# A change to a kernel

A Trainium2 kernel in raw Bass. Each change is traced through the code before it is run; then its result is given, and at the end why.

## The inputs

From the reference program:

~~~python
kernel_name = 'mk_xattn_ffn_d1_seqx_r8_b68cb5'
~~~

The reference program's inputs, by name, type and shape:

~~~text
x: float32 [8, 256, 128]
ctx_1024: float32 [8, 256, 128]
L0_xattn_W_Q: float32 [128, 128]
L0_xattn_W_K: float32 [128, 128]
L0_xattn_W_V: float32 [128, 128]
L0_xattn_W_O: float32 [128, 128]
L0_ffn_Wr: float32 [128, 8]
L0_ffn_br: float32 [8]
L0_ffn_W1: float32 [8, 128, 256]
L0_ffn_b1: float32 [8, 256]
L0_ffn_W2: float32 [8, 256, 128]
L0_ffn_b2: float32 [8, 128]
~~~

## The kernel

This version passes the check below. Parts that the changes do not touch are left out, as marked.

~~~python
from contextlib import ExitStack
import concourse.bass as bass
from concourse import mybir
F32 = mybir.dt.float32
F32R = mybir.dt.float32r
BF16 = mybir.dt.bfloat16
U32 = mybir.dt.uint32
I32 = mybir.dt.int32
ALU = mybir.AluOpType
ACT = mybir.ActivationFunctionType
AX = mybir.AxisListType
# ... lines 12 to 20 stand in the diff
    H, DH = 8, D // 8
    E = br.shape[0]
    HID = 2 * D
    TT = S // P
    NT = B * TT
    HC = HID // P
    PAIRS = H // 2
    UNITS = TT * TT
    HQ = H * P
    BANK = 512
# ... lines 31 to 35 left out
    group_of = {b: g for g, members in enumerate(GROUPS) for b in members}
    region = [len(members) * S for members in GROUPS]
    tiles = [2 * len(members) * TT + E - 1 for members in GROUPS]
    first_tile = [sum(tiles[:g]) for g in range(len(GROUPS))]
    MAXT = -(-max(tiles) // 4) * 4
    BUFS, Y_BUFS, H_BUFS = 6, 6, 3
    with ExitStack() as stack:
        def sb(name, shape, dt=F32):
            return stack.enter_context(nc.sbuf_tensor(name, shape, dt))
        def ps(name, shape, dt=F32):
            return stack.enter_context(nc.psum_tensor(name, shape, dt))
        def sem(name):
            return stack.enter_context(nc.semaphore(name))
        ident = sb("ident", [P, P])
        neg_ident = sb("neg_ident", [P, P], F32R)
# ... lines 51 to 56 stand in the diff
        e_row = [sb(f"e_row{g}", [P, E]) for g in range(len(GROUPS))]
        neg_half = sb("neg_half", [P, 2 * B])
        fill = sb("fill", [P, ROW])
        w_qkvo = sb("w_qkvo", [P, 4, D])
# ... lines 61 to 68 left out
        ln1_neg = sb("ln1_neg", [P, NT])
        ln1_off = sb("ln1_off", [P, NT])
        minus_one = sb("minus_one", [P, NT])
        xn = sb("xn", [P, 3, TT, D])
        xnT = sb("xnT", [P, S])
        q_parts = sb("q_parts", [P, 2, S], F32R)
# ... lines 75 to 81 stand in the diff
        e_sb = sb("e_sb", [P, UNITS, HQ])
        half_sum = sb("half_sum", [P, HQ // 2])
# ... lines 84 to 87 left out
        attn = sb("attn", [P, 2, TT, H, S])
        headsT = sb("headsT", [P, S])
        x1 = sb("x1", [P, NT, D])
        ln2_stats = sb("ln2_stats", [P, TT, 6])
        ln2_mv = sb("ln2_mv", [P, TT, 2])
        ln2_var = sb("ln2_var", [P, TT])
# ... lines 94 to 111 stand in the diff
        count = sb("count", [P, E])
        past_k = sb("past_k", [P, E, E])
# ... lines 114 to 146 left out
        post_ps = ps("post_ps", [P, BANK])
# ... lines 148 to 160 left out
        k_done, k_hi_made, k_lo_made = sem("k_done"), sem("k_hi_made"), sem("k_lo_made")
        q_spilled, k_spilled, k_spilled2 = sem("q_spilled"), sem("k_spilled"), sem("k_spilled2")
        k_stack_in, q_stack_in = [sem("k_stack_in0"), sem("k_stack_in1")], [sem("q_stack_in0"), sem("q_stack_in1")]
        v_done, v_taken = sem("v_done"), sem("v_taken")
        scores_done, max_made, shifted, exp_made = (
            sem("scores_done"), sem("max_made"), sem("shifted"), sem("exp_made"))
        sum_step = sem("sum_step")
        sum_made = [sem(f"sum_made{u}") for u in range(UNITS)]
# ... lines 169 to 174 stand in the diff
            sem("ln1_off_step"), sem("ln1_off_made"), sem("ln2_off_made"))
        k_low_done, q_low_done = sem("k_low_done"), sem("q_low_done")
        x1T_done, x1T_taken, logits_done, logits_made = (
            sem("x1T_done"), sem("x1T_taken"), sem("logits_done"), sem("logits_made"))
        router_step, chosen_made, rank_done, slot_made, slot_step, pos_made = (
            sem("router_step"), sem("chosen_made"), sem("rank_done"), sem("slot_made"), sem("slot_step"), sem("pos_made"))
        gap_made, count_made, table_step, where_done, where_made = (
            sem("gap_made"), sem("count_made"), sem("table_step"), sem("where_done"), sem("where_made"))
        table_made, dup_step, skip_made = sem("table_made"), sem("dup_step"), sem("skip_made")
        filled = [sem(f"filled{g}") for g in range(len(GROUPS))]
# ... lines 185 to 187 left out
        xg_done, xgT_taken, h_done, relu_made, y_done, ids_made, y_made = (
# ... lines 189 to 193 left out
        def wait(eng, semaphore, n):
            if n > 0:
                eng.wait_ge(semaphore, n)
        def group_end(b):
            return b == GROUPS[group_of[b]][-1]
# ... lines 199 to 201 left out
        def last_of_group(n):
            g, at = group_at(n)
            return first_tile[g] + tiles[g] - 1
        def steps_before(i):
            return sum(FFN_STEPS.get(j, 0) for j in range(i))
# ... lines 207 to 223 stand in the diff
            return h_ps[:, 0:P] if b < EARLY else e_rcp[:, u, :]
        def hidden(n):
            if roomy(n) and n % 2:
# ... lines 227 to 232 left out
        def y_ps(n):
            if roomy(n) and n % 2:
                return score_ps[:, 0, BANK:BANK + P]
            return xy_ps[:, 0:P]
        SLOTS = UNITS * B
        PERIODS = B + 2
        def pool_sums(n):
# ... lines 240 to 246 stand in the diff
        def _(sp):
            def spill_k(b):
                sp.wait_ge(k_hi_made, b + 1)
                sp.wait_ge(k_lo_made, b + 1)
                for part, spilled in enumerate((k_spilled, k_spilled2)):
                    src = k_parts[:, part, :].bitcast(F32).unsqueeze(1).to_broadcast([P, 2, S])
# ... lines 253 to 311 left out
            def copy_rows(b):
                sp.wait_ge(x1n_made, b + 1)
# ... lines 314 to 320 stand in the diff
                        spill_k(b + 2)
                    if u == 2:
                        load_k_stack(b + 2)
# ... lines 324 to 330 stand in the diff
                for m in range(loads_before(n), loads_before(n + 1)):
                    load_tile(m)
# ... lines 333 to 348 left out
            spill_q(1)
            load_k_stack(1)
# ... lines 351 to 357 stand in the diff
            for b in GROUPS[0]:
                load_y(b)
            for n in range(tiles[0] + 8, sum(tiles)):
                load_tile(n)
            for b in GROUPS[0]:
# ... lines 363 to 370 left out
        def _(pe):
# ... lines 372 to 387 left out
            def transpose_xn(b):
# ... lines 389 to 391 left out
                for t in range(TT):
                    mm = nc.tensor.transpose(kv_ps[:, t * P:(t + 1) * P], xn[:, b % 3, t, :], ident[:])
# ... lines 394 to 397 left out
            def project_v(b):
                pe.wait_ge(q_hi_made, max(b + 1, 2))
                pe.wait_ge(q_lo_made, max(b + 1, 2))
                wait(pe, v_taken, b)
                for t in range(TT):
                    mm = nc.tensor.matmul(kv_ps[:, t * P:(t + 1) * P], ctxT[:, b, t * P:(t + 1) * P],
                                          w_qkvo[:, 2, :], start=True, stop=True)
                mm.then_inc(v_done, 1)
            def scores(b, u):
                n, kt, qt = UNITS * b + u, u // TT, u % TT
# ... lines 408 to 411 left out
                for j in range(PAIRS):
                    mm = nc.tensor.matmul(
# ... lines 414 to 417 left out
            def subtract_max(b, u):
                pe.wait_ge(max_made, UNITS * b + u + 1)
                m4 = shift_m[:, u % 2, :].unsqueeze(1).to_broadcast([P, BANK // P, P])
                for half in range(2):
                    mm = nc.tensor.matmul(score_ps[:, u % 2, half * BANK:(half + 1) * BANK], neg_ident[:], m4,
                                          start=False, stop=True, skip_group_check=True)
                mm.then_inc(shifted, 1)
            def head_sum(b, u):
                if not 0 <= b < B or sum_by(b, u) != "pe":
# ... lines 427 to 432 stand in the diff
                mm.then_inc(sum_made[u], 1)
            def attend_values(b):
                pe.wait_ge(attn_made, UNITS * (b + 1))
                pe.wait_ge(v_taken, b + 1)
                wait(pe, slot_made, b)
                if b and group_end(b - 1):
                    pe.wait_ge(count_made, group_of[b - 1] + 1)
                for odd in range(2):
# ... lines 441 to 447 stand in the diff
            def project_out(b):
                pe.wait_ge(heads_taken, b + 1)
                for t in range(TT):
                    mm = nc.tensor.matmul(post_ps[:, t * P:(t + 1) * P], headsT[:, t * P:(t + 1) * P],
                                          w_qkvo[:, 3, :], start=True, stop=True)
                mm.then_inc(wo_done, 1)
            def transpose_x1(b):
                pe.wait_ge(x1_made, b + 1)
                pe.wait_ge(x1n_made, b + 1)
                for t in range(TT):
                    mm = nc.tensor.transpose(post_ps[:, t * P:(t + 1) * P], xrow[:, TT * b + t, 0, 0:D], ident[:])
                mm.then_inc(x1T_done, 1)
            def route(b):
                if b == 0:
                    pe.wait_ge(small_in, 32)
                pe.wait_ge(x1T_taken, b + 1)
                for t in range(TT):
                    mm = nc.tensor.matmul(post_ps[:, t * E:(t + 1) * E], x1T[:, t * P:(t + 1) * P], wr_sb[:],
                                          start=True, stop=True)
                mm.then_inc(logits_done, 1)
            def rank(b):
                g = group_of[b]
                if b == 0:
                    pe.wait_ge(pool_made, 1)
                pe.wait_ge(chosen_made, b + 1)
                at, head = TT * b, TT * GROUPS[g][0]
                nc.tensor.matmul(post_ps[:, 32:32 + TT * E], before[:], chosen[:, at:at + TT, :].rearrange("p t e -> p (t e)"),
                                 start=True, stop=False, skip_group_check=True)
                for t in range(head, at):
                    nc.tensor.matmul(post_ps[:, 32:32 + TT * E], ones[:], chosen[:, t:t + 1, :].to_broadcast([P, TT, E]),
                                     start=False, stop=False, skip_group_check=True)
                nc.tensor.matmul(post_ps[:, 32 + E:32 + 2 * E], ones[:], chosen[:, at, :], start=False, stop=True,
                                 skip_group_check=True).then_inc(rank_done, 1)
                if group_end(b):
                    pe.wait_ge(slot_made, b + 1)
                    for t in range(head, at + TT):
                        mm = nc.tensor.matmul(post_ps[:, 64:64 + E], ones[:], chosen[:, t, :], start=(t == head),
                                              stop=(t == at + TT - 1), skip_group_check=True)
                    mm.then_inc(rank_done, 1)
# ... lines 487 to 509 left out
            def expert_up(n):
                pe.wait_ge(wb_in[n % BUFS], 16 * (n // BUFS + 1))
                pe.wait_ge(xgT_taken, n + 1)
                pe.wait_ge(attn_made, UNITS * EARLY)
                wait(pe, relu_made, n - 1 if roomy(n) and roomy(n - 1) else n)
                for c in range(HC):
                    mm = nc.tensor.matmul(hidden(n)[:, c * P:(c + 1) * P], wb[:, n % BUFS, c * P:(c + 1) * P],
                                          xgT[:, n % 3, :], start=True, stop=True)
                mm.then_inc(h_done, 1)
# ... lines 519 to 525 stand in the diff
                mm.then_inc(y_done, 1)
            def place_table(g):
# ... lines 528 to 530 left out
                for c in range(3):
                    mm = nc.tensor.matmul(table_ps(g)[:, c * MAXT:(c + 1) * MAXT], where_f[:, c:c + 1].to_broadcast([P, P]),
                                          ident[:, 0:MAXT], start=True, stop=True)
                mm.then_inc(where_done, 1)
            def step(k):
                if tile_at(k, 0) is not None:
                    find_experts(tile_at(k, 0))
                    transpose_tile(tile_at(k, 0))
                if tile_at(k, 1) is not None:
                    expert_up(tile_at(k, 1))
                if tile_at(k, 2) is not None:
                    expert_down(tile_at(k, 2))
            def turn(n):
                b, u = divmod(n, UNITS)
                old, done, coming = b - 2, b - 1, b + 2
                if n == TABLE_TURNS[0]:
                    place_table(0)
                elif n == TABLE_TURNS[1]:
                    place_table(1)
                if u == 1:
                    if coming < B:
# ... lines 552 to 566 stand in the diff
                    if coming < B:
                        transpose_xn(coming)
# ... lines 569 to 590 stand in the diff
            project_k(0)
            transpose_xn(0)
# ... lines 593 to 596 left out
            scores(0, 0)
            scores(0, 1)
# ... lines 599 to 605 stand in the diff
        @block.scalar
        def _(act):
            def take(dst, src, done, b, made):
                act.wait_ge(done, b + 1)
                nc.scalar.activation(dst, src, ACT.Copy).then_inc(made, 1)
            def normalise(dst, src, off, rstd, t):
                return nc.scalar.activation(dst, src, ACT.Identity, bias=off[:, t:t + 1], scale=rstd[:, t:t + 1])
            def make_xn(b):
                act.wait_ge(ln1_off_made, 1 if b == 2 else 2)
                wait(act, xnT_done, b - 2)
                for t in range(TT * b, TT * b + TT):
# ... lines 617 to 622 stand in the diff
                op.then_inc(x1n_made, 1)
            def take_k_lo(b):
                act.wait_ge(k_low_done, b - 1)
                nc.scalar.activation(k_parts[:, 1, :], kv_ps[:, 0:S], ACT.Copy).then_inc(k_lo_made, 1)
            def take_q_lo(b):
                act.wait_ge(q_low_done, b - 1)
                nc.scalar.activation(q_parts[:, 1, :], kv_ps[:, 0:S], ACT.Copy).then_inc(q_lo_made, 1)
            def take_k_hi(b):
                wait(act, k_spilled, 16 * b)
                wait(act, k_spilled2, 16 * b)
                take(k_parts[:, 0, :], kv_ps[:, 0:S], k_done, b, k_hi_made)
            def take_xnT(b):
                wait(act, q_done, b)
                take(xnT[:], kv_ps[:, 0:S], xnT_done, b, xnT_taken)
            def take_q_hi(b):
# ... lines 638 to 647 stand in the diff
                act.wait_ge(shifted, n + 1)
                wait(act, attn_made, n - 3)
                nc.scalar.activation(e_sb[:, u, :], score_ps[:, u % 2, :], ACT.Exp, scale=SCALE).then_inc(exp_made, 1)
            def invert_sum(b, u):
# ... lines 652 to 654 left out
                nc.scalar.activation(log_sum[:, u, :], src, ACT.Ln).then_inc(log_made, 1)
# ... lines 656 to 658 left out
            def take_heads(b):
                wait(act, wo_done, b)
                take(headsT[:], post_ps[:, 0:S], av_done, b, heads_taken)
            def take_x1T(b):
                wait(act, logits_done, b)
                take(x1T[:], post_ps[:, 0:S], x1T_done, b, x1T_taken)
# ... lines 665 to 667 left out
            def relu(n):
                act.wait_ge(h_done, n + 1)
                wait(act, y_done, n - H_BUFS + 1)
# ... lines 671 to 674 left out
            def step(k):
                if tile_at(k, 0) is not None:
                    take_xgT(tile_at(k, 0))
# ... lines 678 to 684 stand in the diff
                b, u = divmod(n, UNITS)
# ... lines 686 to 714 stand in the diff
                    if coming < B:
                        take_q_hi(coming)
# ... lines 717 to 723 stand in the diff
            x_rows = x.rearrange("b (t p) d -> p (b t) d", p=P)
# ... lines 725 to 727 left out
            act.dma_start(x_all[:, 2 * TT:NT, :], x_rows[:, 2 * TT:NT, :]).then_inc(x_in, 16)
            act.dma_start(wr_sb[:], wr).then_inc(small_in, 16)
            act.dma_start(br_sb[:], br.unsqueeze(0).to_broadcast([P, E])).then_inc(small_in, 16)
# ... lines 731 to 735 left out
            take_q_hi(1)
# ... lines 737 to 743 stand in the diff
            for k in range(tiles[0] + 2, sum(tiles) + 4):
                step(k)
        @block.vector
        def _(dve):
# ... lines 748 to 763 left out
            def add_residual(b):
                dve.wait_ge(wo_done, b + 1)
                nc.vector.tensor_tensor(x1[:, TT * b:TT * b + TT, :].rearrange("p t d -> p (t d)"), post_ps[:, 0:S],
                                        x_all[:, TT * b:TT * b + TT, :].rearrange("p t d -> p (t d)"),
                                        ALU.add).then_inc(x1_made, 1)
            def ln2(b):
                dve.wait_ge(x1_made, b + 1)
                for t in range(TT):
                    op = nc.vector.bn_stats(ln2_stats[:, t, :], x1[:, TT * b + t, :])
                op.then_inc(ln2_step, 1)
                dve.wait_ge(ln2_step, 2 * b + 1)
                for t in range(TT):
# ... lines 776 to 782 stand in the diff
                dve.wait_ge(q_hi_made, b + 1)
                nc.vector.tensor_tensor(q_parts[:, 1, :], kv_ps[:, 0:S], q_parts[:, 0, :].bitcast(F32),
                                        ALU.subtract).then_inc(q_lo_made, 1)
            def k_lo(b):
                wait(dve, k_spilled2, 16 * b)
                dve.wait_ge(k_hi_made, b + 1)
                nc.vector.tensor_tensor(k_parts[:, 1, :], kv_ps[:, 0:S], k_parts[:, 0, :].bitcast(F32),
                                        ALU.subtract).then_inc(k_lo_made, 1)
# ... lines 791 to 794 left out
            def head_sum(b, u):
                if sum_by(b, u) != "dve":
                    return
                dve.wait_ge(exp_made, UNITS * b + u + 1)
                nc.vector.tensor_reduce(e_sum[:, u, :], e_sb[:, u, :].rearrange("p (h q) -> p q h", h=H),
                                        AX.X, ALU.add).then_inc(sum_made[u], 1)
            def normalize(b, u):
                kt, qt = u // TT, u % TT
                dve.wait_ge(rcp_made, UNITS * b + u + 1)
                if u == 0:
                    wait(dve, av_done, b - 1)
                nc.vector.tensor_tensor(attn[:, b % 2, kt, :, qt * P:(qt + 1) * P],
                                        e_sb[:, u, :].rearrange("p (h q) -> p h q", h=H),
# ... lines 808 to 840 stand in the diff
                nc.vector.tensor_tensor(slot[:], post_ps[:, 32:32 + TT * E].rearrange("p (t e) -> p t e", e=E),
# ... lines 842 to 853 stand in the diff
            def make_table(g):
                steps = iter(range(TABLE_STEPS * g + 1, TABLE_STEPS * (g + 1) + 1))
                def made(op):
                    op.then_inc(table_step, 1)
                    dve.wait_ge(table_step, next(steps))
# ... lines 859 to 889 left out
            def take_table(g):
                dve.wait_ge(where_done, g + 1)
                nc.vector.tensor_copy(where[g][:], table_ps(g)[:, 0:2 * MAXT].rearrange("p (c n) -> p c n", c=2)).then_inc(where_made, 1)
                nc.vector.tensor_scalar(is_dup[:], table_ps(g)[:, 2 * MAXT:3 * MAXT], row_no[:, 0:1], 0.0, ALU.add,
                                        ALU.is_lt).then_inc(dup_step, 1)
                dve.wait_ge(dup_step, g + 1)
                nc.vector.tensor_scalar(skip[g][:], is_dup[:], float(NOWHERE), None, ALU.mult).then_inc(skip_made, 1)
            def give_y(n):
# ... lines 898 to 900 left out
                wait(dve, y_sent[n % Y_BUFS], 16 * (n // Y_BUFS))
                dve.wait_ge(xt_in[n % BUFS], 16 * (n // BUFS + 1))
                nc.vector.tensor_tensor(ids[:, n % Y_BUFS:n % Y_BUFS + 1], xt[:, n % BUFS, D:D + 1].bitcast(U32), skip[g][:, at:at + 1],
                                        ALU.max).then_inc(ids_made, 1)
                dve.wait_ge(y_done, n + 1)
                nc.vector.tensor_tensor(y[:, n % Y_BUFS, :], y_ps(n), wb[:, n % BUFS, B2_AT:B2_AT + D], ALU.add).then_inc(y_made, 1)
            def give_step(k):
                if tile_at(k, 2) is not None:
# ... lines 909 to 914 stand in the diff
                nc.vector.reciprocal(gate1[:, at], gap_exp1[:, at]).then_inc(gate_step, 1)
                dve.wait_ge(gate_step, 2 * g + 2)
                nc.vector.tensor_tensor(gate2[:, at], gate1[:, at], gap_exp[:, at], ALU.mult).then_inc(gates_made, 1)
            def combine(b):
                g = group_of[b]
# ... lines 920 to 929 left out
                for t in range(TT):
                    at = TT * b + t
                    op = nc.vector.scalar_tensor_tensor(out=y_out[:, b % 4, t, :], in0=y_in[:, b % 4, 1, t, :],
                                                        scalar=gate2[:, at:at + 1], in1=with_y1[:, b % 2, t, :],
                                                        op0=ALU.mult, op1=ALU.add)
                op.then_inc(out_made, 1)
            def turn(n):
                b, u = divmod(n, UNITS)
                old, done = b - 2, b - 1
                if 0 < n < SLOTS:
# ... lines 940 to 971 stand in the diff
            ln1(0, TT, 0)
# ... lines 973 to 976 left out
            nc.vector.tensor_scalar(neg_ident[:], ident[:], -1.0, None, ALU.mult).then_inc(neg_ident_made, 1)
# ... lines 978 to 981 left out
            nc.vector.memset(v_pad[:], 0.0).then_inc(v_zeroed, 1)
            q_lo(1)
# ... lines 984 to 990 stand in the diff
            make_gates(0)
            make_gates(1)
            for k, n in enumerate(range(tiles[0] + 8, sum(tiles))):
                if k % 2 == 0 and k // 2 < len(GROUPS[0]):
                    combine(GROUPS[0][k // 2])
# ... lines 996 to 999 left out
        def _(pool):
# ... lines 1001 to 1012 left out
            def head_sum(b, u):
                if sum_by(b, u) != "pool":
                    return
                at = 2 * pool_sums(UNITS * b + u)
                pool.wait_ge(exp_made, UNITS * b + u + 1)
                e = e_sb[:, u, :]
                nc.gpsimd.tensor_tensor(half_sum[:], e[:, 0:HQ // 2], e[:, HQ // 2:HQ], ALU.add).then_inc(sum_step, 1)
                pool.wait_ge(sum_step, at + 1)
                nc.gpsimd.tensor_tensor(quarter_sum[:], half_sum[:, 0:HQ // 4], half_sum[:, HQ // 4:HQ // 2],
                                        ALU.add).then_inc(sum_step, 1)
                pool.wait_ge(sum_step, at + 2)
                nc.gpsimd.tensor_tensor(e_sum[:, u, :], quarter_sum[:, 0:P], quarter_sum[:, P:2 * P],
                                        ALU.add).then_inc(sum_made[u], 1)
            def ln2_end(b):
                pool.wait_ge(ln2_var_made, b + 1)
                wait(pool, x1n_made, b)
                nc.gpsimd.tensor_tensor(ln2_rstd[:], ln2_var[:], neg_half[:, 0:TT], ALU.pow).then_inc(ln2_rstd_made, 1)
# ... lines 1030 to 1045 stand in the diff
            def send_y(n):
                pool.wait_ge(ids_made, n + 1)
                pool.wait_ge(y_made, n + 1)
                nc.gpsimd.indirect_dma_start(
                    ytok, bass.IndirectOffsetOnAxis(ap=ids[:, n % Y_BUFS:n % Y_BUFS + 1], axis=0), y[:, n % Y_BUFS, :], None,
                    bounds_check=2 * B * S - 1, oob_is_err=False).then_inc(y_sent[n % Y_BUFS], 16)
            def send_step(k):
                if tile_at(k, 2) is not None:
# ... lines 1054 to 1070 stand in the diff
            nc.gpsimd.memset(ident[:], 0.0).then_inc(ident_zeroed, 1)
            pool.wait_ge(ident_zeroed, 1)
            nc.gpsimd.affine_select(out=ident[:], in_=ident[:], compare_op=ALU.not_equal, fill=1.0, base=0,
                                    pattern=[[-1, P]], channel_multiplier=1).then_inc(ident_made, 1)
# ... lines 1075 to 1082 left out
            nc.gpsimd.affine_select(out=before[:], in_=ones[:], compare_op=ALU.is_gt, fill=0.0, base=0,
                                    pattern=[[1, P]], channel_multiplier=-1).then_inc(const_step, 1)
            nc.gpsimd.affine_select(out=tri[:], in_=tri[:], compare_op=ALU.is_ge, fill=0.0, base=0,
                                    pattern=[[1, E], [-1, E]], channel_multiplier=0).then_inc(const_step, 1)
            nc.gpsimd.iota(fill[:, D:D + 1].bitcast(I32), pattern=[[0, 1]], base=NOWHERE,
                           channel_multiplier=1).then_inc(const_step, 1)
            ln1_rest(2 * TT, 3 * TT, 2)
            ln1_rest(3 * TT, NT, 3)
            for n in range(2 * B):
                c, b = n // B, n % B
                op = nc.gpsimd.iota(xrow[:, TT * b:TT * b + TT, c, D].bitcast(I32), pattern=[[P, TT]],
                                    base=c * B * S + b * S, channel_multiplier=1)
# ... lines 1095 to 1100 stand in the diff
                nc.gpsimd.iota(e_row[g][:], pattern=[[region[g], E]], base=0, channel_multiplier=0,
                               allow_small_or_imprecise_dtypes=True)
# ... lines 1103 to 1109 stand in the diff
def kernel(x, ctx_1024, L0_xattn_W_Q, L0_xattn_W_K, L0_xattn_W_V, L0_xattn_W_O, L0_ffn_Wr, L0_ffn_br,
           L0_ffn_W1, L0_ffn_b1, L0_ffn_W2, L0_ffn_b2):
# ... lines 1112 to 1114 left out
    E, HID = L0_ffn_b1.shape
# ... lines 1116 to 1141 left out
~~~

## The check

Each version is built for the chip and then run in the instruction-level simulator with its race detector on. The run must end, and the outputs must be finite and agree with the reference within bounds. A version can fail by a data race, a semaphore race, a deadlock, NaN or inf, wrong values, a read of memory that it has not written, or a refusal by the build. The simulator fills memory that was never written with NaN and refuses most reads of bytes that still belong to an earlier tile.

## Change 1, to the kernel above

~~~diff
--- before.py
+++ after.py
@@ -12,9 +12,10 @@
 P = 128
 EPS = 1e-5
 GROUPS = ((0, 1, 2, 3), (4, 5, 6, 7))
-FFN_STEPS = {26: 2, 27: 2, 28: 2, 29: 2, 30: 2, 31: 2, 32: 2, 33: 2, 34: 1, 35: 1, 36: 2, 37: 2, 38: 2, 39: 1}
+FFN_STEPS = {27: 2, 29: 2, 31: 3, 32: 1, 33: 2, 34: 2, 35: 2, 36: 1, 37: 1, 38: 2, 39: 1, 40: 6}
 EARLY = 6
-HEAD_SUMS = (("pe", "pool", "pe", "pool"),) * EARLY + (("pool", "dve", "pool", "dve"),) * 2
+HEAD_SUMS = (("pool", "pe", "pool", "pe"),) * 8
+LATE_NORM = 5
 NOWHERE = 1 << 16
 def build(nc, x, ctx_t, w_attn, wr, br, w_experts, w2_experts, out):
     B, S, D = x.shape
@@ -51,6 +52,7 @@
         before = sb("before", [P, P], BF16)
         ones = sb("ones", [P, P], BF16)
         iota8 = sb("iota8", [P, E])
+        iota8_u = sb("iota8_u", [P, E], U32)
         row_no = sb("row_no", [P, 1])
         tri = sb("tri", [P, E, E])
         at_k = sb("at_k", [P, E])
@@ -75,7 +77,7 @@
         k_parts = sb("k_parts", [P, 2, S], F32R)
         k_stack = sb("k_stack", [P, 2, PAIRS, S], F32R)
         q_stack = sb("q_stack", [P, 2, PAIRS, 2, S], F32R)
-        v_pad = sb("v_pad", [P, 3, TT, H, 32])
+        v_pad = sb("v_pad", [P, 4, TT, H, 32])
         q_scratch = nc.dram_tensor("q_scratch", (2, P, 2, S), F32, kind="Internal").ap()
         k_scratch = nc.dram_tensor("k_scratch", (2, 2, P, 2, S), F32, kind="Internal").ap()
         shift_m = sb("shift_m", [P, 2, P], F32R)
@@ -94,18 +96,17 @@
         ln2_rstd = sb("ln2_rstd", [P, TT])
         ln2_neg = sb("ln2_neg", [P, TT])
         ln2_off = sb("ln2_off", [P, TT])
+        ln2_log = sb("ln2_log", [P, TT])
         xrow = sb("xrow", [P, NT, 2, ROW])
         x1T = sb("x1T", [P, S])
         logits = sb("logits", [P, TT, E])
-        top8 = sb("top8", [P, TT, 8])
+        top8 = sb("top8", [P, NT, 8])
         top8_at = sb("top8_at", [P, TT, 8], U32)
-        top2_at = sb("top2_at", [P, 2, TT])
         gap = sb("gap", [P, NT])
-        onehot = sb("onehot", [P, 2, TT, E])
+        onehot = sb("onehot", [P, 2, TT, E], BF16)
         chosen = sb("chosen", [P, NT, E], BF16)
         slot = sb("slot", [P, TT, E])
         slot_of = sb("slot_of", [P, 2, TT, E])
-        pos_f = sb("pos_f", [P, 2, TT])
         pos = sb("pos", [P, 2, NT], U32)
         xg = [nc.dram_tensor(f"xg{g}", (E * region[g], ROW), F32, kind="Internal").ap() for g in range(len(GROUPS))]
         ytok = nc.dram_tensor("ytok", (2 * B * S, D), F32, kind="Internal").ap()
@@ -169,6 +170,7 @@
         log_made, rcp_made, attn_made = sem("log_made"), sem("rcp_made"), sem("attn_made")
         av_done, heads_taken, wo_done, x1_made = (
             sem("av_done"), sem("heads_taken"), sem("wo_done"), sem("x1_made"))
+        ln2_log_made = sem("ln2_log_made")
         ln2_step, ln2_var_made, ln2_neg_made, ln2_rstd_made, x1n_made, xrow_made = (
             sem("ln2_step"), sem("ln2_var_made"), sem("ln2_neg_made"), sem("ln2_rstd_made"), sem("x1n_made"), sem("xrow_made"))
         ln1_off_step, ln1_off_made, ln2_off_made = (
@@ -207,17 +209,19 @@
         def steps_in(i):
             return range(steps_before(i), steps_before(i + 1))
         FREE = tiles[0]
-        assert steps_before(UNITS * (B + 2)) == tiles[0] + 2
+        assert sum(FFN_STEPS.values()) == tiles[0] + 2
         def tile_at(step, lag):
             g = 0 if step < tiles[0] + 2 else 1
             at = step - lag - (tiles[0] + 2) * g
             return first_tile[g] + at if 0 <= at < tiles[g] else None
         def roomy(n):
             return n >= FREE
-        def mid_step(i):
-            return steps_in(i)[0:1]
-        def late_steps(i):
-            return steps_in(i)[1:]
+        def slot_of_step(k):
+            return next(i for i in sorted(FFN_STEPS) if k in steps_in(i))
+        def downs_before(i):
+            return max(0, min(tiles[0], steps_before(i) - 2))
+        def last_pe_sum(i):
+            return max(m for m in range(min(i, SLOTS)) if sum_by(m // UNITS, m % UNITS) == "pe")
         def sum_by(b, u):
             return HEAD_SUMS[b][u]
         def rcp_at(b, u):
@@ -240,7 +244,8 @@
             return sum(1 for k in range(n) if sum_by(k // UNITS, k % UNITS) == "pool")
         def table_ps(g):
             return kv_ps if g == 0 else post_ps
-        TABLE_TURNS = (UNITS * (GROUPS[0][-1] + 3), UNITS * (GROUPS[1][-1] + 2) + 3)
+        TURNS = UNITS * PERIODS + 2
+        TABLE_TURNS = (UNITS * (GROUPS[0][-1] + 3) + 2, UNITS * (GROUPS[1][-1] + 3))
         FIRST_LOADS = min(FFN_STEPS) - 1
         block = stack.enter_context(nc.Block())
         @block.sync
@@ -314,7 +319,7 @@
                 sp.dma_start(xrow[:, TT * b:TT * b + TT, 1, 0:D], xrow[:, TT * b:TT * b + TT, 0, 0:D]).then_inc(xrow_made, 16)
             def turn(n):
                 b, u = divmod(n, UNITS)
-                if u == 1 and 0 <= b - 2 < B:
+                if u == 2 and 0 <= b - 2 < B:
                     copy_rows(b - 2)
                 if b + 2 < B:
                     if u == 1:
@@ -324,7 +329,7 @@
                     if u == 3:
                         spill_q(b + 2)
                         load_q_stack(b + 2)
-                if n == UNITS:
+                if n == 2 * UNITS:
                     load_weights()
                 elif n == 3 * UNITS:
                     prefill(1)
@@ -351,7 +356,7 @@
             load_q_stack(1)
             sp.dma_start(ctxT[:, 3:B, :], ctx_t[3:B].rearrange("b d s -> d b s")).then_inc(ctx_rest_in, 16)
             prefill(0)
-            for n in range(UNITS * PERIODS + 1):
+            for n in range(TURNS):
                 turn(n)
             for n in range(tiles[0], tiles[0] + 8):
                 load_tile(n)
@@ -427,6 +432,7 @@
                     return
                 pe.wait_ge(exp_made, UNITS * b + u + 1)
                 wait(pe, log_made, UNITS * b + u - 1)
+                wait(pe, y_made, downs_before(UNITS * b + u + 1))
                 for h in range(H):
                     mm = nc.tensor.matmul(xy_ps[:, 0:P], ident[:], e_sb[:, u, h * P:(h + 1) * P],
                                           start=(h == 0), stop=(h == H - 1))
@@ -441,7 +447,7 @@
                     for kt in range(TT):
                         for g in range(PAIRS):
                             h = 2 * g + odd
-                            mm = nc.tensor.matmul(post_ps[32 * g:32 * g + 32, 0:S], v_pad[:, b % 3, kt, h, :],
+                            mm = nc.tensor.matmul(post_ps[32 * g:32 * g + 32, 0:S], v_pad[:, b % 4, kt, h, :],
                                                   attn[:, b % 2, kt, h, :], start=(odd == 0 and kt == 0),
                                                   stop=(odd == 1 and kt == TT - 1))
                 mm.then_inc(av_done, 1)
@@ -519,7 +525,8 @@
             def expert_down(n):
                 pe.wait_ge(relu_made, n + 1)
                 wait(pe, y_made, n - 1 if roomy(n) and roomy(n - 1) else n)
-                pe.wait_ge(log_made, UNITS * EARLY)
+                if not roomy(n):
+                    pe.wait_ge(log_made, last_pe_sum(slot_of_step(n + 2)) + 1)
                 for c in range(HC):
                     mm = nc.tensor.matmul(y_ps(n), hT[:, n % H_BUFS, c, :], weights(n, c),
                                           start=(c == 0), stop=(c == HC - 1))
@@ -552,15 +559,17 @@
                         low_k(coming)
                 elif u == 2:
                     if 0 <= old < B:
-                        rank(old)
+                        transpose_x1(old)
                 elif u == 3:
                     if coming < B:
                         low_q(coming)
+                    if 0 <= old < B:
+                        rank(old)
                 if n < SLOTS:
                     subtract_max(b, u)
                 if u == 0:
                     if 0 <= old < B:
-                        transpose_x1(old)
+                        project_out(old)
                     if coming < B:
                         project_k(coming)
                 elif u == 1:
@@ -569,22 +578,18 @@
                 elif u == 2:
                     if coming < B:
                         project_q(coming)
+                    if 0 <= old < B:
+                        route(old)
+                else:
+                    if coming < B:
+                        project_v(coming)
                     if 0 <= done < B:
                         attend_values(done)
-                else:
-                    if 0 <= done < B:
-                        project_out(done)
-                    if coming < B:
-                        project_v(coming)
                 if 0 < n <= SLOTS:
                     head_sum((n - 1) // UNITS, (n - 1) % UNITS)
-                for k in mid_step(n):
-                    step(k)
                 if n + 2 < SLOTS:
                     scores((n + 2) // UNITS, (n + 2) % UNITS)
-                if u == 0 and 0 <= old < B:
-                    route(old)
-                for k in late_steps(n):
+                for k in steps_in(n):
                     step(k)
             pe.wait_ge(ident_made, 1)
             pe.wait_ge(wq_in, 16)
@@ -599,7 +604,7 @@
             project_v(0)
             project_v(1)
             pe.wait_ge(neg_ident_made, 1)
-            for n in range(UNITS * PERIODS + 1):
+            for n in range(TURNS):
                 turn(n)
             for k in range(tiles[0] + 2, sum(tiles) + 4):
                 step(k)
@@ -617,6 +622,12 @@
                     op = normalise(xn[:, b % 3, t - TT * b, :], x_all[:, t, :], ln1_off, ln1_rstd, t)
                 op.then_inc(xn_made, 1)
             def make_x1n(b):
+                if b >= LATE_NORM:
+                    act.wait_ge(ln2_var_made, b + 1)
+                    nc.scalar.activation(ln2_log[:], ln2_var[:], ACT.Ln).then_inc(ln2_log_made, 1)
+                    act.wait_ge(ln2_log_made, b + 1 - LATE_NORM)
+                    nc.scalar.activation(ln2_rstd[:], ln2_log[:], ACT.Exp, scale=-0.5).then_inc(ln2_rstd_made, 1)
+                    return
                 act.wait_ge(ln2_off_made, b + 1)
                 for t in range(TT):
                     op = normalise(xrow[:, TT * b + t, 0, 0:D], x1[:, TT * b + t, :], ln2_off, ln2_rstd, t)
@@ -638,10 +649,10 @@
                 wait(act, q_spilled, 16 * b)
                 take(q_parts[:, 0, :], kv_ps[:, 0:S], q_done, b, q_hi_made)
             def take_v(b):
-                wait(act, av_done, b - 2)
+                wait(act, av_done, b - 3)
                 if b == 0:
                     act.wait_ge(v_zeroed, 1)
-                dst = v_pad[:, b % 3].rearrange("p k (j o) (a d) -> p (k j) (o a) d", o=2, d=DH)[:, :, 0:4:3, :]
+                dst = v_pad[:, b % 4].rearrange("p k (j o) (a d) -> p (k j) (o a) d", o=2, d=DH)[:, :, 0:4:3, :]
                 take(dst, kv_ps[:, 0:S].rearrange("p (n o d) -> p n o d", o=2, d=DH), v_done, b, v_taken)
             def exponentiate(b, u):
                 n = UNITS * b + u
@@ -678,7 +689,7 @@
                 if tile_at(k, 1) is not None:
                     relu(tile_at(k, 1))
             def gates_exp(g):
-                act.wait_ge(gap_made, GROUPS[g][-1] + 1)
+                act.wait_ge(gap_made, g + 1)
                 at = slice(TT * GROUPS[g][0], TT * GROUPS[g][-1] + TT)
                 nc.scalar.activation(gap_exp[:, at], gap[:, at], ACT.Exp).then_inc(gap_exp_made, 1)
             def turn(n):
@@ -686,29 +697,30 @@
                 old, done, coming = b - 2, b - 1, b + 2
                 if u == 0:
                     if 0 <= old < B:
-                        make_x1n(old)
+                        take_heads(old)
                 elif u == 1:
                     if coming < B:
                         take_k_lo(coming)
+                elif u == 2:
+                    if 0 <= old < B:
+                        take_x1T(old)
                 elif u == 3:
-                    if 0 <= done < B:
-                        take_heads(done)
                     if coming < B:
                         take_q_lo(coming)
                 if n < SLOTS:
                     exponentiate(b, u)
-                if u == 0 and 0 <= old < B:
-                    take_x1T(old)
                 if 2 <= n < SLOTS + 2:
                     invert_sum((n - 2) // UNITS, (n - 2) % UNITS)
-                for k in mid_step(n):
-                    step(k)
                 if u == 0:
                     if coming < B:
                         take_k_hi(coming)
                     if b + 3 < B:
                         make_xn(b + 3)
+                    if LATE_NORM <= old < B:
+                        make_x1n(old)
                 elif u == 1:
+                    if 0 <= old < LATE_NORM:
+                        make_x1n(old)
                     if coming < B:
                         take_xnT(coming)
                 elif u == 2:
@@ -717,7 +729,7 @@
                 else:
                     if coming < B:
                         take_v(coming)
-                for k in late_steps(n):
+                for k in steps_in(n):
                     step(k)
             act.dma_start(w_qkvo[:], w_attn).then_inc(wq_in, 16)
             nc.scalar.preload_act_table_set("natural_log_exp_and_others")
@@ -737,7 +749,7 @@
             make_xn(2)
             take_v(0)
             take_v(1)
-            for n in range(UNITS * PERIODS + 1):
+            for n in range(TURNS):
                 turn(n)
             gates_exp(0)
             gates_exp(1)
@@ -776,7 +788,7 @@
                     op = nc.vector.bn_aggr(ln2_mv[:, t, :], ln2_stats[:, t, :])
                 op.then_inc(ln2_step, 1)
                 dve.wait_ge(ln2_step, 2 * b + 2)
-                wait(dve, ln2_off_made, b)
+                wait(dve, x1n_made, b)
                 nc.vector.tensor_scalar(ln2_var[:], ln2_mv[:, :, 1], EPS, None, ALU.add).then_inc(ln2_var_made, 1)
                 nc.vector.tensor_scalar(ln2_neg[:], ln2_mv[:, :, 0], -1.0, None, ALU.mult).then_inc(ln2_neg_made, 1)
             def q_lo(b):
@@ -808,33 +820,33 @@
                                         rcp_at(b, u).unsqueeze(1).to_broadcast([P, H, P]),
                                         ALU.mult).then_inc(attn_made, 1)
             def choose_experts(b):
-                at = 5 * b
                 if b == 0:
                     dve.wait_ge(small_in, 32)
                     dve.wait_ge(pool_made, 1)
+                at, here = 3 * b, slice(TT * b, TT * b + TT)
                 dve.wait_ge(logits_done, b + 1)
                 nc.vector.tensor_tensor(logits[:], post_ps[:, 0:TT * E].rearrange("p (t e) -> p t e", e=E),
                                         br_sb[:].unsqueeze(1).to_broadcast([P, TT, E]), ALU.add).then_inc(logits_made, 1)
                 dve.wait_ge(logits_made, b + 1)
                 for t in range(TT):
-                    op = nc.vector.max(top8[:, t, :], logits[:, t, :])
+                    op = nc.vector.max(top8[:, TT * b + t, :], logits[:, t, :])
                 op.then_inc(router_step, 1)
                 dve.wait_ge(router_step, at + 1)
                 for t in range(TT):
-                    op = nc.vector.max_index(top8_at[:, t, :], top8[:, t, :], logits[:, t, :])
+                    op = nc.vector.max_index(top8_at[:, t, :], top8[:, TT * b + t, :], logits[:, t, :])
                 op.then_inc(router_step, 1)
-                nc.vector.tensor_tensor(gap[:, TT * b:TT * b + TT], top8[:, :, 1], top8[:, :, 0],
-                                        ALU.subtract).then_inc(gap_made, 1)
                 dve.wait_ge(router_step, at + 2)
-                nc.vector.tensor_copy(top2_at[:], top8_at[:, :, 0:2].rearrange("p t c -> p c t")).then_inc(router_step, 1)
+                nc.vector.tensor_tensor(onehot[:], iota8_u[:].unsqueeze(1).unsqueeze(1).to_broadcast([P, 2, TT, E]),
+                                        top8_at[:, :, 0:2].rearrange("p t c -> p c t").unsqueeze(3).to_broadcast([P, 2, TT, E]),
+                                        ALU.is_equal).then_inc(router_step, 1)
                 dve.wait_ge(router_step, at + 3)
-                for c in range(2):
-                    nc.vector.tensor_tensor(onehot[:, c], iota8[:].unsqueeze(1).to_broadcast([P, TT, E]),
-                                            top2_at[:, c, :].unsqueeze(2).to_broadcast([P, TT, E]),
-                                            ALU.is_equal).then_inc(router_step, 1)
-                dve.wait_ge(router_step, at + 5)
-                nc.vector.tensor_tensor(chosen[:, TT * b:TT * b + TT, :], onehot[:, 0], onehot[:, 1],
-                                        ALU.add).then_inc(chosen_made, 1)
+                nc.vector.tensor_tensor(chosen[:, here, :], onehot[:, 0], onehot[:, 1], ALU.add).then_inc(chosen_made, 1)
+            def make_x1n(b):
+                dve.wait_ge(ln2_rstd_made, b + 1)
+                for t in range(TT):
+                    op = nc.vector.tensor_scalar(xrow[:, TT * b + t, 0, 0:D], x1[:, TT * b + t, :], ln2_mv[:, t, 0:1],
+                                                 ln2_rstd[:, t:t + 1], ALU.subtract, ALU.mult)
+                op.then_inc(x1n_made, 1)
             def take_rank(b):
                 g = group_of[b]
                 dve.wait_ge(rank_done, b + 1 + sum(1 for c in range(b) if group_end(c)))
@@ -842,12 +854,10 @@
                                         e_row[g][:].unsqueeze(1).to_broadcast([P, TT, E]), ALU.add).then_inc(slot_made, 1)
             def place_rows(b):
                 dve.wait_ge(slot_made, b + 1)
-                for c in range(2):
-                    nc.vector.tensor_tensor(slot_of[:, c], onehot[:, c], slot[:], ALU.mult).then_inc(slot_step, 1)
-                dve.wait_ge(slot_step, 3 * b + 2)
-                nc.vector.tensor_reduce(pos_f[:], slot_of[:], AX.X, ALU.add).then_inc(slot_step, 1)
-                dve.wait_ge(slot_step, 3 * b + 3)
-                nc.vector.tensor_copy(pos[:, :, TT * b:TT * b + TT], pos_f[:]).then_inc(pos_made, 1)
+                nc.vector.tensor_tensor(slot_of[:], onehot[:], slot[:].unsqueeze(1).to_broadcast([P, 2, TT, E]),
+                                        ALU.mult).then_inc(slot_step, 1)
+                dve.wait_ge(slot_step, b + 1)
+                nc.vector.tensor_reduce(pos[:, :, TT * b:TT * b + TT], slot_of[:], AX.X, ALU.add).then_inc(pos_made, 1)
             def take_count(g):
                 dve.wait_ge(rank_done, GROUPS[g][-1] + 1 + g + 1)
                 nc.vector.tensor_copy(count[:], post_ps[:, 64:64 + E]).then_inc(count_made, 1)
@@ -909,6 +919,7 @@
                     give_y(tile_at(k, 2))
             def make_gates(g):
                 at = slice(TT * GROUPS[g][0], TT * GROUPS[g][-1] + TT)
+                nc.vector.tensor_tensor(gap[:, at], top8[:, at, 1], top8[:, at, 0], ALU.subtract).then_inc(gap_made, 1)
                 dve.wait_ge(gap_exp_made, g + 1)
                 nc.vector.tensor_scalar(gap_exp1[:, at], gap_exp[:, at], 1.0, None, ALU.add).then_inc(gate_step, 1)
                 dve.wait_ge(gate_step, 2 * g + 1)
@@ -940,32 +951,31 @@
                     head_max(b, u)
                 if n == 1:
                     ln1(3 * TT, NT, 3)
-                if 0 < n <= SLOTS:
-                    head_sum((n - 1) // UNITS, (n - 1) % UNITS)
-                for k in late_steps(n - 1):
+                if u == 3 and 0 <= old < B:
+                    take_rank(old)
+                elif n == TABLE_TURNS[0]:
+                    take_table(0)
+                elif n == TABLE_TURNS[1]:
+                    take_table(1)
+                for k in steps_in(n - 1):
                     give_step(k)
                 if 3 <= n < SLOTS + 3:
                     normalize((n - 3) // UNITS, (n - 3) % UNITS)
-                if u == 1 and 0 <= old < B:
+                if u == 0 and 0 <= old < B:
+                    add_residual(old)
+                    ln2(old)
+                if u == 1 and LATE_NORM <= old < B:
+                    make_x1n(old)
+                if n == TABLE_TURNS[0] - 1:
+                    make_table(0)
+                if u == 2 and 0 <= old < B:
                     choose_experts(old)
-                if u == 2 and 0 <= old < B:
-                    take_rank(old)
+                if u == 3 and 0 <= old < B:
                     place_rows(old)
                     if group_end(old):
                         take_count(group_of[old])
                     if old == GROUPS[1][-1]:
                         make_table(1)
-                if u == 3 and 0 <= done < B:
-                    add_residual(done)
-                    ln2(done)
-                if n == TABLE_TURNS[0] - 1:
-                    make_table(0)
-                elif n == TABLE_TURNS[0]:
-                    take_table(0)
-                elif n == TABLE_TURNS[1]:
-                    take_table(1)
-                for k in mid_step(n):
-                    give_step(k)
             TABLE_STEPS = 14
             nc.vector.memset(q_stack[:, 0].bitcast(F32), 0.0).then_inc(q_zeroed[0], 1)
             dve.wait_ge(x0_in, 16)
@@ -984,7 +994,7 @@
             dve.wait_ge(x_in, 16)
             ln1(2 * TT, 3 * TT, 2)
             head_max(0, 0)
-            for n in range(UNITS * PERIODS + 1):
+            for n in range(TURNS):
                 turn(n)
             for n in range(tiles[0], tiles[0] + 8):
                 give_y(n)
@@ -1030,16 +1040,14 @@
                 pool.wait_ge(ln2_rstd_made, b + 1)
                 pool.wait_ge(ln2_neg_made, b + 1)
                 nc.gpsimd.tensor_tensor(ln2_off[:], ln2_neg[:], ln2_rstd[:], ALU.mult).then_inc(ln2_off_made, 1)
-            def send_rows(b, t):
+            def send_rows(b):
                 g = group_of[b]
-                if t == 0:
-                    if b == GROUPS[g][0]:
-                        pool.wait_ge(filled[g], 16)
-                    pool.wait_ge(pos_made, b + 1)
-                    pool.wait_ge(x1n_made, b + 1)
-                    pool.wait_ge(xrow_made, 16 * (b + 1))
-                at = TT * b + t
-                for c in range(2):
+                if b == GROUPS[g][0]:
+                    pool.wait_ge(filled[g], 16)
+                pool.wait_ge(pos_made, b + 1)
+                pool.wait_ge(x1n_made, b + 1)
+                pool.wait_ge(xrow_made, 16 * (b + 1))
+                for at, c in [(t, c) for t in range(TT * b, TT * b + TT) for c in range(2)]:
                     nc.gpsimd.indirect_dma_start(
                         xg[g], bass.IndirectOffsetOnAxis(ap=pos[:, c, at:at + 1], axis=0), xrow[:, at, c, :], None,
                     ).then_inc(sent[g], 16)
@@ -1054,17 +1062,13 @@
                     send_y(tile_at(k, 2))
             def turn(n):
                 b, u = divmod(n, UNITS)
-                if u == 0 and 0 <= b - 2 < B:
+                if u == 0 and 0 <= b - 3 < B:
+                    send_rows(b - 3)
+                if u == 1 and 0 <= b - 2 < LATE_NORM:
                     ln2_end(b - 2)
                 if 0 < n <= SLOTS:
                     head_sum((n - 1) // UNITS, (n - 1) % UNITS)
-                if u == 3 and 0 <= b - 2 < B:
-                    send_rows(b - 2, 0)
-                if u == 0 and 0 <= b - 3 < B:
-                    send_rows(b - 3, 1)
-                for k in late_steps(n - 1):
-                    send_step(k)
-                for k in mid_step(n):
+                for k in steps_in(n - 1):
                     send_step(k)
             nc.gpsimd.memset(neg_half[:], -0.5).then_inc(neg_half_made, 1)
             nc.gpsimd.memset(minus_one[:], -1.0).then_inc(neg_half_made, 1)
@@ -1095,6 +1099,7 @@
             op.then_inc(ids_placed, 1)
             nc.gpsimd.iota(iota8[:], pattern=[[1, E]], base=0, channel_multiplier=0,
                            allow_small_or_imprecise_dtypes=True)
+            nc.gpsimd.iota(iota8_u[:].bitcast(I32), pattern=[[1, E]], base=0, channel_multiplier=0)
             nc.gpsimd.iota(at_k[:], pattern=[[P, E]], base=0, channel_multiplier=0,
                            allow_small_or_imprecise_dtypes=True)
             for g in range(len(GROUPS)):
@@ -1103,7 +1108,7 @@
             nc.gpsimd.iota(row_no[:], pattern=[[0, 1]], base=0, channel_multiplier=1,
                            allow_small_or_imprecise_dtypes=True).then_inc(pool_made, 1)
             pool.wait_ge(ids_placed, 1)
-            for n in range(UNITS * PERIODS + 1):
+            for n in range(TURNS):
                 turn(n)
             for n in range(tiles[0], sum(tiles)):
                 send_y(n)
~~~

### Trace

1. Hunks in order.
- Constants: `FFN_STEPS`, `HEAD_SUMS`, new `LATE_NORM = 5`.
- Buffers: `iota8_u` added, `v_pad` 3 to 4, `ln2_log` added, `top8` now `[P, NT, 8]`, `onehot` BF16, `top2_at` and `pos_f` gone.
- Semaphore `ln2_log_made` added.
- Helpers: `slot_of_step`, `downs_before`, `last_pe_sum`; `mid_step` and `late_steps` gone. `TURNS`, `TABLE_TURNS` moved.
- SP: `copy_rows` at u 2, weights at turn 8, loop to `TURNS`.
- PE: `head_sum` waits `y_made`; `attend_values` uses `b % 4`; `expert_down` waits on `last_pe_sum`; the `post_ps` chain is shifted later.
- ACT: late `make_x1n` by Ln/Exp, `take_v` waits `av_done` b-3, `gates_exp` waits `gap_made` g+1, turn reordered.
- DVE: `ln2` waits `x1n_made`, `choose_experts` and `place_rows` shortened, DVE `make_x1n` added, the `gap` subtraction moved into `make_gates`, turn reordered.
- Pool: `send_rows` merged, `ln2_end` only for b < 5, `iota8_u` written.

2. Constants. The old `FFN_STEPS` sum is 25, so `tiles[0]` = 23 and E = 8. The new sum is 2+2+3+1+2+2+2+1+1+2+1+6 = 25, so the assert holds. `TURNS` = 4*10+2 = 42; turns run 0 to 41, and DVE serves `steps_in(40)` at turn 41. `TABLE_TURNS` = (26, 40). DVE makes table 0 at turn 25, after `take_count(0)` at turn 23; PE places it at turn 26, and step 0 is at turn 27.

3. `v_pad`. Does `take_v(4)` overwrite slot 0 too early? It waits `av_done` 1, which is `attend_values(0)`. `take_v(3)` uses fresh slot 3, zeroed by the whole-tensor memset. Closed by `wait(act, av_done, b - 3)`.

4. The `post_ps` chain for one old batch. PE issues attend (u 3), project_out (u 0), transpose_x1 and route (u 2), rank (u 3). The waits are `heads_taken`, `x1_made`/`x1n_made`, `x1T_taken`, `chosen_made`; the next attend waits `slot_made` and, at group end, `count_made`. Each earlier reader of the bank finishes before the next write.

5. `xy_ps` shared by PE head sums and non-roomy `expert_down`. At turn 30, `head_sum` 29 waits `y_made` 2 (`steps_before(30)` = 4, less 2). DVE gives steps 2 and 3 at turn 30 after `head_max(30)`, whose scores PE issued at turn 28. At turn 32, `y_made` 5 comes from steps 4 to 6. In the other direction, step 7 at turn 32 waits `log_made` 32, and ACT takes log 31 only at turn 33. Could ACT be held? No exponentiation remains after turn 31, ACT turn 32 needs `av_done` 7 and `ln2_var_made` 7, both reachable from PE work before step 7, and its step 7 needs PE's transpose and `expert_up(6)`, issued before that `expert_down`. That is no cycle. Turns 29 and 31 ask for logs 27 and 29, taken by ACT in the same turn after a shift PE has already issued.

6. Several steps per turn. `expert_down(3)` at turn 31 waits `y_made` 3, given at DVE turn 32. DVE turn 31 needs `scores_done` 32 (PE turn 29), rank 5 (early PE turn 31) and `rcp_made` 29, among others, so DVE gets there.

7. Late norm. ACT writes `ln2_rstd` for b = 5 after `ln2_var_made` 6. DVE reached that increment behind `wait(dve, x1n_made, b)` with b = 5, so Pool's and ACT's increments for b < 5 precede the new ones. DVE's `ln2_mv` rewrite at b = 6 follows `choose_experts(5)`, which depends on `transpose_x1(5)` and so on `x1n_made` 6. (x - mean) * exp(-0.5 ln(var+eps)) is the same norm. Ln and Exp share the preloaded set, as the Trainium skill's "ScalarE: Activation LUTs" lists.

8. Router. `router_step` gets 3 increments per batch and `at = 3 * b` matches. `iota8_u` is written before `row_no`'s `pool_made`, which DVE awaits. `onehot` uses three free dims and small integers, exact in BF16. `slot_step` gets one per batch, and the wait is b+1. Whether the builder accepts an add reduction into U32 `pos` is not shown by any printed line, and the Trainium skill does not say.

9. The `gap` move. The removed lines incremented `gap_made` once per batch in `choose_experts`. Now only `make_gates(g)` increments it: `nc.vector.tensor_tensor(gap[:, at], ...).then_inc(gap_made, 1)`. ACT waits in `gates_exp(g)`: `act.wait_ge(gap_made, g + 1)`. Where does each stand in its queue?
- ACT: turns 0 to 41, then `gates_exp(0)`, `gates_exp(1)`, then `for k in range(tiles[0] + 2, sum(tiles) + 4): step(k)`, k from 25.
- DVE: turns 0 to 41, then `for n in range(tiles[0], tiles[0] + 8): give_y(n)`, n from 23 to 30, and only then `make_gates(0)`.

10. Following tile 23. `give_y(23)` has `dve.wait_ge(y_done, n + 1)`, so `y_done` 24. Turns cover steps 0 to 24, hence `expert_down` 0 to 22, so `y_done` stands at 23. `expert_down(23)` belongs to step 27 in PE's last loop and waits `relu_made` 24. `relu(22)`, at step 23, was the last inside turns, so `relu_made` is 23. `relu(23)` is ACT step 26, behind `gates_exp(0)`. `tile_at(25, 0)` = 23, so even `take_xgT(23)` is behind it.

11. Could anything break that ring? ACT waits for `gap_made` 1; DVE reaches its increment only after `give_y(23)`; that waits for PE's `expert_down(23)`; PE waits for ACT's `relu(23)`. Before the change `choose_experts` raised `gap_made` during turns, so ACT passed `gates_exp` freely. No other printed line increments `gap_made`. The cycle holds for every schedule, since each engine's waits stand in program order.

12. Remaining places. `send_rows(7)` at Pool turn 40 follows `pos_made` 8 from DVE turn 39 and the SP copy from turn 38. `make_x1n(7)` at DVE turn 37 awaits ACT turn 36. The body of `loads_before` is left out and is not judged.

13. Weighing. The three-engine cycle after turn 41 is certain. The U32 reduction is only a possible build refusal, with no printed rule behind it. Forecast: the run stops with ACT on `gap_made`, DVE on `y_done` and PE waiting for ACT's work, a deadlock.

Verdict before the run: it deadlocks (chance of passing: 3 in 100).

### Result

The version was refused by the build.

~~~text
ValueError: Not accumulating in float32! This might be a precision bug. Fix or silence `with nc.allow_low_precision(reason=...):`
  line 758, in build: @block.vector
  line 998, in _: turn(n)
  line 974, in turn: place_rows(old)
  line 860, in place_rows: nc.vector.tensor_reduce(pos[:, :, TT * b:TT * b + TT], slot_of[:], AX.X, ALU.add).then_inc(pos_made, 1)
~~~

## Trying a fix

The build refuses `nc.vector.tensor_reduce(pos[:, :, TT * b:TT * b + TT], slot_of[:], AX.X, ALU.add)` in `place_rows`, called from DVE's `turn(n)`. `pos` is declared `U32`, so this add reduction does not accumulate in float32. The change caused this by dropping `pos_f` and the copy; step 8 left acceptance open. A repair can sum in F32 and convert afterwards, with two `slot_step` increments per batch and waits at `2 * b + 1` and `2 * b + 2`. Allowing low precision would only silence the check. The refusal also hides the ring of steps 9 to 11: ACT waits for `gap_made` 1, which DVE raises only after `give_y(23)`. Both `gap` subtractions therefore belong after DVE's turns and before that `give_y` loop. Other points of the change can stay.

~~~diff
--- before.py
+++ after.py
@@ -108,4 +108,5 @@
         slot = sb("slot", [P, TT, E])
         slot_of = sb("slot_of", [P, 2, TT, E])
+        pos_f = sb("pos_f", [P, 2, TT])
         pos = sb("pos", [P, 2, NT], U32)
         xg = [nc.dram_tensor(f"xg{g}", (E * region[g], ROW), F32, kind="Internal").ap() for g in range(len(GROUPS))]
@@ -857,6 +858,8 @@
                 nc.vector.tensor_tensor(slot_of[:], onehot[:], slot[:].unsqueeze(1).to_broadcast([P, 2, TT, E]),
                                         ALU.mult).then_inc(slot_step, 1)
-                dve.wait_ge(slot_step, b + 1)
-                nc.vector.tensor_reduce(pos[:, :, TT * b:TT * b + TT], slot_of[:], AX.X, ALU.add).then_inc(pos_made, 1)
+                dve.wait_ge(slot_step, 2 * b + 1)
+                nc.vector.tensor_reduce(pos_f[:], slot_of[:], AX.X, ALU.add).then_inc(slot_step, 1)
+                dve.wait_ge(slot_step, 2 * b + 2)
+                nc.vector.tensor_copy(pos[:, :, TT * b:TT * b + TT], pos_f[:]).then_inc(pos_made, 1)
             def take_count(g):
                 dve.wait_ge(rank_done, GROUPS[g][-1] + 1 + g + 1)
@@ -918,7 +921,9 @@
                 if tile_at(k, 2) is not None:
                     give_y(tile_at(k, 2))
+            def make_gap(g):
+                at = slice(TT * GROUPS[g][0], TT * GROUPS[g][-1] + TT)
+                nc.vector.tensor_tensor(gap[:, at], top8[:, at, 1], top8[:, at, 0], ALU.subtract).then_inc(gap_made, 1)
             def make_gates(g):
                 at = slice(TT * GROUPS[g][0], TT * GROUPS[g][-1] + TT)
-                nc.vector.tensor_tensor(gap[:, at], top8[:, at, 1], top8[:, at, 0], ALU.subtract).then_inc(gap_made, 1)
                 dve.wait_ge(gap_exp_made, g + 1)
                 nc.vector.tensor_scalar(gap_exp1[:, at], gap_exp[:, at], 1.0, None, ALU.add).then_inc(gate_step, 1)
@@ -997,4 +1002,6 @@
             for n in range(TURNS):
                 turn(n)
+            make_gap(0)
+            make_gap(1)
             for n in range(tiles[0], tiles[0] + 8):
                 give_y(n)
~~~

The reduction writes F32 again, and the copy makes the U32 indices, as in the passing kernel. `slot_step` rises twice per batch, matching both waits. `gap_made` reaches 2 before DVE waits on tile 23, so ACT can pass `gates_exp` and reach `relu(23)`. `pos_f` adds four floats per partition. The main risk is a fault hidden by the refusal, in the rest of DVE, in Pool or in the new bank ordering, since nothing has been simulated yet. Chance of passing: 70 in 100.

The patched version deadlocked.

~~~text
DeadlockException: Deadlock detected!
simulate(): machine quiescent with 7 timeline(s) still parked — deadlock:
  Core 0: PE waits for DVE, DVE waits for PE.
  Core 0: PE is stuck at I-2848 (EventSemaphore, just before kernel.py:532): y_made (Sem209) is 8 and must be >= 9. DVE I-5438 (TensorTensor, kernel.py:919) would add 1, but comes 3 instructions after I-5433, where DVE is stuck; 37 more instructions would add to it.
  Core 0: DVE is stuck at I-5433 (TensorTensor, kernel.py:854): rank_done (Sem174) is 7 and must be >= 8. PE I-2867 (Matmult, kernel.py:486) would add 1, but comes 10 instructions after I-2848, where PE is stuck; 2 more instructions would add to it.
[cut]
~~~

### A second try, on top of the first

The build refusal is gone; the run shows a deadlock that it hid. `rank_done` 8 in `take_rank(b)` is `b + 1` plus one group end, so `b` is 6, at turn 35. `FFN_STEPS` puts 2+2+3+1+2 = 10 steps before turn 34, so that turn runs steps 10 and 11. Step 11's `expert_down(9)` waits for `y_made` 9. DVE's `give_y(8)` belongs to step 10, served at turn 35, but the change places it after `take_rank(6)`. That waits for PE's `rank(6)`, in turn 35 behind step 11. Turn 39 repeats this: steps 16 and 17 against `take_rank(7)`. DVE must serve `steps_in(n - 1)` before it waits for a rank of turn n. Moving the give loop keeps the step schedule. The cut part is not judged.

~~~diff
--- before.py
+++ after.py
@@ -957,4 +957,6 @@
                 if n == 1:
                     ln1(3 * TT, NT, 3)
+                for k in steps_in(n - 1):
+                    give_step(k)
                 if u == 3 and 0 <= old < B:
                     take_rank(old)
@@ -963,6 +965,4 @@
                 elif n == TABLE_TURNS[1]:
                     take_table(1)
-                for k in steps_in(n - 1):
-                    give_step(k)
                 if 3 <= n < SLOTS + 3:
                     normalize((n - 3) // UNITS, (n - 3) % UNITS)
~~~

At turns 35 and 39 DVE first gives tiles whose PE work lies in turn 34 or 38, so PE reaches `rank` and `take_rank` can follow. Table 0 is taken at turn 26, before any step, and table 1 serves only group 1, so neither is needed earlier. `slot` is still written before `place_rows`. The remaining risk lies in left-out load waits, or in a race or wrong value later in the run. Chance of passing: 74 in 100.

The patched version passed the check.

The patched version passed, in the simulator and not on a chip. The pass bears out the F32 sum and the new order at turns 35 and 39. No run tested `make_gap` alone, so the `gap_made` ring rests on the code. The patch cures, and gives up only the early `take_rank`; `take_table(1)` moved with it without need. The first try's "Other points of the change can stay" is false: the give loop's place could not.

## Why change 1 failed

The builder's rule, given by the message, is that an add reduction accumulates in float32. That the output's type decides it is read from the repair, which leaves the F32 input `slot_of` alone. Before the change `pos_f` met that rule.

The second rule is that a give which PE needs in turn n - 1 may not stand behind a DVE wait for PE's turn n. Previously `late_steps(n - 1)` came before `take_rank(old)`.

The trace in hindsight. Step 8 reached the reduction into U32 `pos` and left it open because no printed line showed a refusal, and step 13 ranked it as only possible. The U32 declaration, `ALU.add` and the removed `pos_f` staging were all printed, and a build refusal comes before any deadlock.

Step 6 is incomplete: of the turns with several steps it followed DVE past turn 31, where `take_rank` needs a rank that PE issues early in that turn, after a turn without steps. It did not test turns 34 and 38, each of which has two steps and is followed by a turn with a rank. The run after the first try stopped on the first of them; the second is by the code and was not reached.

So step 13's stopping point is wrong as well: once built, the program stops before the last loops. The ring of steps 9 to 11 holds in the code, but no run reached it.

To carry over. When a change folds an F32 reduction and its converting copy into one instruction, check the output's declared dtype against the builder's float32 accumulation rule first. When several pipeline steps share a turn, trace every such turn against the other engine's waits that stand before its matching steps.
